# A change to a kernel

A Trainium2 kernel in raw Bass. Each change is traced through the code before it is run; then its result is given, and at the end why.

## The inputs

From the reference program:

~~~python
kernel_name = 'mk_gnn_resnorm_d2_gnn_r32_3a46ba'
~~~

The reference program's inputs, by name, type and shape:

~~~text
x: float32 [50000, 160]
src: int32 [25000]
dst: int32 [25000]
edge_attr_16: float32 [25000, 16]
edge_attr_4: float32 [25000, 4]
edge_attr_64: float32 [25000, 64]
node_vec1: float32 [50000, 1]
L0_gnn_lin1_ws: float32 [64, 64]
L0_gnn_lin1_wv: float32 [32, 32]
L0_gnn_fc_w1: float32 [64, 64]
L0_gnn_fc_w2: float32 [64, 224]
L0_gnn_sc_ws: float32 [64, 96]
L0_gnn_sc_wv: float32 [32, 32]
L0_gnn_lin2_ws: float32 [96, 96]
L0_gnn_lin2_wv: float32 [128, 32]
L1_gnn_Wfc1: float32 [16, 64]
L1_gnn_Wfc2: float32 [64, 192]
L1_gnn_Wsc0: float32 [64, 64]
L1_gnn_Wsc1: float32 [32, 32]
L1_gnn_Wl1_0: float32 [64, 64]
L1_gnn_Wl1_1: float32 [32, 32]
L1_gnn_Wl2_s: float32 [96, 64]
L1_gnn_Wl2_v: float32 [96, 32]
L1_gnn_Wa: float32 [96, 1]
~~~

## The kernel

This version passes the check below. Parts that the changes do not touch are left out, as marked.

~~~python
import math
import numpy as np
import concourse.bass as bass
from concourse import mybir
from contextlib import ExitStack
F32 = mybir.dt.float32
I32 = mybir.dt.int32
ALU = mybir.AluOpType
ACT = mybir.ActivationFunctionType
P = 128
N, E = 50000, 25000
S, V = 64, 32
D = S + 3 * V
M = S + 2 * V
PAIR = 2 * P
NP = -(-E // PAIR)
T = 4
GROUP = T * P
NG = -(-N // GROUP)
N_PAD = NG * GROUP
ROWS = N_PAD + PAIR
H = 64
EPS = 1e-5
WARM = 6
LAYERS = [
    dict(R=64, W=224, SO=96, SG=96, ROW=192, cross=True),
    dict(R=16, W=192, SO=65, SG=64, ROW=162, cross=False),
]
PACK = [("fc1_0", 2 * H), ("fc1_1", 2 * H), ("fc2_0", 224), ("fc2_1", 384),
        ("lin1_m0", M), ("lin1_m1", M), ("lin1_z0", 2 * V), ("lin1_z1", 2 * V),
        ("mapA0", 128), ("mapA1", 97), ("mapB0", 96), ("mapB1", 96), ("mapC", 96),
# ... lines 32 to 36 left out
PACKED = at_
def wait_count(eng, sem, n):
    if not isinstance(n, int) or n > 0:
        eng.wait_ge(sem, n)
def run_stages(eng, base, count, depth, stages, unroll=4):
    assert (count - depth) % unroll == 0
    for k in range(base, base + depth):
        for lag, f in stages:
            if k - lag >= base:
                f(k - lag, k - lag - base, (k - lag) % unroll)
    with eng.Fori(base + depth, base + count - unroll + 1, unroll) as i:
        for r in range(unroll):
            for lag, f in stages:
                f(i + (r - lag), i + (r - lag - base), (base + depth + r - lag) % unroll)
    for k in range(base + count, base + count + depth):
        for lag, f in stages:
            if k - lag < base + count:
                f(k - lag, k - lag - base, (k - lag) % unroll)
def first_of(u, ring):
    return NG + (u - NG) % ring
def landed(j, turn, ring, per=16):
    return (j - turn) * (per // ring) + per
def stored(n, turn, per=16):
    return per * len(range(turn, n, 4))
RING = 8
SHARED = 7
def shared(m):
    return isinstance(m, int) and m >= NG - SHARED
def program(nc, A, out):
    ctx = ExitStack()
    with ctx:
        def sb(name, shape, dt=F32):
            return ctx.enter_context(nc.sbuf_tensor(name, shape, dt))
        def two(name, shape, dt=F32):
            return [sb(f"{name}{u}", shape, dt) for u in range(2)] * (RING // 2)
        def four(name, shape, dt=F32):
            return [sb(f"{name}{u}", shape, dt) for u in range(4)] * (RING // 4)
        def eight(name, shape, dt=F32):
            return [sb(f"{name}{u}", shape, dt) for u in range(RING)]
        def sem(name):
            return ctx.enter_context(nc.semaphore(name))
        def sem4(name):
            return [sem(f"{name}{u}") for u in range(4)] * (RING // 4)
        def dram(name, shape):
            return nc.dram_tensor(name, shape, F32, kind="Internal").ap()
        x1_rows = dram("x1_rows", (N_PAD, D))
        base_rows = dram("base_rows", (N_PAD, D))
        table = [dram(f"table{l}", (ROWS, LAYERS[l]["ROW"])) for l in range(2)]
        ident = sb("ident", [P, P])
        weights = sb("weights", [P, PACKED])
        def packed(name, rows=P):
            return weights[0:rows, PLACE[name]]
# ... lines 89 to 97 left out
        zeros = sb("zeros", [P, 16 * 192])
        earlier = sb("earlier", [P, PAIR])
# ... lines 100 to 107 left out
        to_spare = sb("to_spare", [P, NP * 2])
        a_all = sb("a_all", [P, NG, T])
        half_a = sb("half_a", [P, NG, T])
        src_all = sb("src_all", [P, NP * 2], I32)
        xg = [sb(f"xg{u}", [P, 2, D + 1]) for u in range(RING)]
        attrT = eight("attrT", [P, P])
        dst_row = four("dst_row", [P, PAIR], I32)
        xgT = two("xgT", [P, 3, P])
        xz = two("xz", [P, 2, V])
        hidT = two("hidT", [P, P])
        hs = two("hs", [P, 2, D + 2 * V])
        mid = two("mid", [P, 2, 352])
        midT = two("midT", [P, 6, P])
# ... lines 121 to 146 left out
        both = sb("both", [P, 2 * T, 2])
        minus_and_two = sb("minus_and_two", [P, 2, 2 * T])
        norm2 = [sb(f"norm{h}", [P, 2, 2 * T]) for h in range(RING // 2)]
        shift = [norm2[u // 2][:, 0, u % 2 * T:(u % 2 + 1) * T] for u in range(RING)]
        rstd = [norm2[u // 2][:, 1, u % 2 * T:(u % 2 + 1) * T] for u in range(RING)]
        y = four("y", [P, T, D])
        small2 = [sb(f"small{h}", [P, 4, 2, T]) for h in range(RING // 2)]
        W1 = LAYERS[1]["ROW"]
        tab1_2 = [w[:, :, 0:T * W1].rearrange("p g (t c) -> p g t c", c=W1) for w in tab2]
        tab1 = [tab1_2[u // 2][:, u % 2, :, :] for u in range(RING)]
        ps = ctx.enter_context(nc.psum_tensor("ps", [P, 8 * 512], F32))
        def bank(b, n=512):
            return ps[:, b * 512:b * 512 + n]
        xgT_ps = bank(0, 384).rearrange("p (k e) -> p k e", k=3)
# ... lines 161 to 167 left out
        def rows_of(b, n):
            return ps[:, b * 512:(b + 2) * 512].rearrange("p (t c) -> p t c", t=T)[:, :, 0:n]
# ... lines 170 to 175 left out
        s_w = sem("weights_loaded")
        s_all = sem("edge_arrays_loaded")
        s_fill = sem("weights_cleared")
        s_scaled = sem("weights_scaled")
        s_pconst = sem("pool_constants_made")
        s_step = sem("constants_step")
        s_zero = [sem(f"table{l}_zeroed") for l in range(2)]
        s_src = sem("src_loaded")
        s_attr = [sem(f"attr_loaded{u}") for u in range(RING)]
        s_attr0 = sem("attr_cleared")
        s_drow = sem4("dst_row_loaded")
        s_gather = [sem(f"rows_gathered{u}") for u in range(RING)]
        s_scat = sem4("sums_scattered")
        s_sptick = sem("sp_waited")
        s_atick = sem("act_waited")
        s_dtick = sem("dve_waited")
        s_xz = sem("z_gathered_together")
# ... lines 193 to 214 left out
        s_same = sem("same_dst_ready")
# ... lines 216 to 264 left out
        for l in range(2):
            SG = LAYERS[l]["SG"]
# ... lines 267 to 269 left out
        def planes(ap):
            return ap.rearrange("p t (i c) -> p t i c", c=V)
        block = ctx.enter_context(nc.Block())
        @block.sync
        def _(sp):
            sp.dma_start(src_all[:, :], A["src_col"]).then_inc(s_src, 16)
            sp.dma_start(weights[:, :], A["weights"]).then_inc(s_w, 16)
            sp.dma_start(dst_all[:, :], A["dst_col"]).then_inc(s_all, 16)
            sp.dma_start(attr_all[:, :, :].rearrange("p a b -> p (a b)"), A["attr6"]).then_inc(s_all, 16)
            sp.dma_start(a_all[:, :, :].rearrange("p g t -> p (g t)"), A["a_node"]).then_inc(s_all, 16)
            for l in range(2):
                base = l * NP
                def load_attr(j, m, u, early=False):
                    if l == 0 and isinstance(m, int) and 4 <= m < RING and not early:
                        return
                    wait_count(sp, s_hid, j - 7)
                    R2 = 2 * LAYERS[l]["R"]
                    sp.dma_start(attrT[u][0:R2, :], A[f"attrT{l}"][bass.ds(m, 1)].rearrange("a k e -> k (a e)")).then_inc(s_attr[u], 16)
                def load_dst_row(j, m, u):
                    wait_count(sp, s_same, j - 3)
                    sp.dma_start(dst_row[u][:, :], A["dst_row"][bass.ds(m, 1), :].partition_broadcast(P)).then_inc(s_drow[u], 16)
                def clear_table0(j, m, u):
                    if isinstance(m, int) and m == 3:
                        for k in range(4, RING):
                            load_attr(k, k, k, early=True)
                        sp.wait_ge(s_fill, 1)
                        W0 = LAYERS[0]["ROW"]
                        for k in range(25):
                            n = min(2048, ROWS - k * 2048)
                            sp.dma_start(table[0][k * 2048:k * 2048 + n, :].rearrange("(p r) c -> p (r c)", p=P),
                                         zeros[:, 0:n // P * W0]).then_inc(s_zero[0], 16)
                def clear_table1(j, m, u):
                    if not (isinstance(m, int) and m >= NP - 8):
                        sp.wait_ge(s_scat[u % 4], landed(j, u % 4, 4, 32))
                    sp.dma_start(table[1][bass.ds(m * GROUP, GROUP), :].rearrange("(p t) c -> p (t c)", t=T),
                                 zeros[:, 0:T * LAYERS[1]["ROW"]]).then_inc(s_zero[1], 16)
                def load_x1(g, m, u):
                    v = u % 4
                    wait_count(sp, s_bstore[v], landed(g - 4, first_of(v, 4), 4))
                    sp.sem_inc(s_sptick, 1)
                    sp.dma_start(x1g[v][:, :, :].rearrange("p t c -> p (t c)"),
                                 x1_rows[bass.ds(m * GROUP, GROUP), :].rearrange("(p t) c -> p (t c)", t=T)).then_inc(s_x1[v], 32)
                def store_base(g, m, u):
                    v = u % 4
                    sp.wait_ge(s_z1, 2 * (g + 1 - NG))
                    sp.dma_start(base_rows[bass.ds(m * GROUP, GROUP), :].rearrange("(p t) c -> p (t c)", t=T),
                                 x1g[v][:, :, :].rearrange("p t c -> p (t c)")).then_inc(s_bstore[v], 16)
                assert NP == NG
                if l == 1:
                    sp.wait_ge(s_attr0, 1)
                    for u in range(4):
                        sp.wait_ge(s_store[u], stored(NG, u))
                run_stages(sp, base, NP, 10, [(0, load_attr), (0, load_dst_row)] +
                           ([(0, clear_table0), (8, clear_table1)] if l == 0 else [(4, store_base), (0, load_x1)]), RING)
                W = LAYERS[l]["ROW"]
                def load_turned(g, m, u):
                    wait_count(sp, s_xb, g - 7)
                    sp.dma_start(xzT[u][:, :], A["xzT"][bass.ds(m, 1)].rearrange("a k n -> k (a n)")).then_inc(s_nxT[u], 16)
                def load_base(g, m, u):
                    wait_count(sp, s_res, g - 7)
                    sp.sem_inc(s_sptick, 1)
                    sp.dma_start(x1g[u][:, :, :].rearrange("p t c -> p (t c)"),
                                 base_rows[bass.ds(m * GROUP, GROUP), :].rearrange("(p t) c -> p (t c)", t=T)).then_inc(s_base[u], 16)
                def load_table(g, m, u):
                    if isinstance(m, int) and m == 0:
                        for v in range(4):
                            sp.wait_ge(s_scat[v], stored((l + 1) * NP, v, 32))
                    if l == 0:
                        wait_count(sp, s_f, g - 7)
                        sp.sem_inc(s_sptick, 1)
                    wait_count(sp, s_res if l else s_fhalf, g - 7)
                    sp.sem_inc(s_sptick, 1)
                    sp.dma_start(tab2[u // 2][:, u % 2, 0:T * W],
                                 table[l][bass.ds(m * GROUP, GROUP), :].rearrange("(p t) c -> p (t c)", t=T)).then_inc(s_nx[u], 16)
                def store_last():
                    to = x1_rows if l == 0 else out
                    for m in range(NG - SHARED, NG):
                        u = (l * NG + m) % RING
                        sp.wait_ge(s_y, l * NG + m + 1)
                        sp.wait_ge(s_yrest, SHARED * l + m - (NG - SHARED) + 1)
                        sp.dma_start(to[m * GROUP:(m + 1) * GROUP, :].rearrange("(p t) c -> p (t c)", t=T),
                                     y[u][:, :, :].rearrange("p t c -> p (t c)")).then_inc(s_store[u], 16)
                if l == 0:
                    run_stages(sp, 0, NG, 10, [(0, load_turned), (1, load_table)], RING)
                    store_last()
                    sp.dma_start(table[1][N_PAD:ROWS, :].rearrange("(p t) c -> p (t c)", p=P),
                                 zeros[:, 0:2 * LAYERS[1]["ROW"]]).then_inc(s_zero[1], 16)
                else:
                    for u in range(4):
                        sp.wait_ge(s_bstore[u], landed(2 * NG - 4 + (u - 2 * NG) % 4, first_of(u, 4), 4))
                    run_stages(sp, NG, NG, 10, [(0, load_base), (2, load_table)], RING)
                    store_last()
            for u in range(4):
                sp.wait_ge(s_store[u], stored(2 * NG, u))
        @block.gpsimd
        def _(pool):
# ... lines 366 to 368 left out
            nc.gpsimd.memset(minus_and_two[:, :, :], 2.0)
            nc.gpsimd.iota(spare_i[:, :, :], pattern=[[0, NP], [P, 2]], base=N_PAD, channel_multiplier=1).then_inc(s_step, 1)
            pool.wait_ge(s_step, 1)
            nc.gpsimd.affine_select(out=ident[:, :], in_=ident[:, :], compare_op=ALU.not_equal, fill=1.0,
                                    base=0, pattern=[[-1, P]], channel_multiplier=1)
# ... lines 374 to 376 left out
            for l in range(2):
                rows, width = (A["x_rows"], D + 1) if l == 0 else (x1_rows, D)
                def gather(j):
                    wait_count(pool, s_xgT, j - RING + 1)
                    if l == 0:
                        wait_count(pool, s_ea, j - RING + 1)
                    for t in range(2):
                        at = (j - l * NP) * 2 + t
                        pool.indirect_dma_start(
                            out=xg[j % RING][:, t, 0:width], out_offset=None, in_=rows,
                            in_offset=bass.IndirectOffsetOnAxis(ap=src_all[:, at:at + 1], axis=0)).then_inc(s_gather[j % RING], 16)
                def scatter(j):
                    pool.wait_ge(s_sumsb, j + 1)
                    if l == 0:
                        pool.wait_ge(s_row, j + 1)
                    if j > 0:
                        pool.wait_ge(s_scat[(j - 1) % 4], landed(j - 1, (j - 1) % 4, 4, 32))
                    if j == l * NP:
                        pool.wait_ge(s_zero[l], 16 * (25 if l == 0 else NG + 1))
                    W = LAYERS[l]["ROW"]
                    for t in range(2):
                        at = (j - l * NP) * 2 + t
                        pool.indirect_dma_start(
                            out=table[l], out_offset=bass.IndirectOffsetOnAxis(ap=row_all[:, at:at + 1], axis=0),
                            in_=sums[j % 4][:, t, 0:W], in_offset=None, compute_op=ALU.add).then_inc(s_scat[j % 4], 16)
                if l == 0:
                    pool.wait_ge(s_src, 16)
                else:
                    for u in range(4):
                        pool.wait_ge(s_store[u], stored(NG, u))
                for k in range(l * NP, (l + 1) * NP + RING):
                    if k < (l + 1) * NP:
                        gather(k)
                    if k - RING >= l * NP:
                        scatter(k - RING)
                def powers(g, m, u):
                    if u % 2 == 0:
                        return
                    h = u // 2
                    st = stats2[h][:, :, :, :].rearrange("p g t s -> p (g t) s")
                    tt, ts = nc.gpsimd.tensor_tensor, nc.gpsimd.tensor_scalar
                    pool.wait_ge(s_bn, g + 1)
                    tt(apart[:, :], st[:, :, 1], st[:, :, 4], ALU.subtract)
                    tt(both[:, :, :], st[:, :, 1:3], st[:, :, 4:6], ALU.add).then_inc(s_p1, 2)
                    pool.wait_ge(s_p1, g + 1)
                    tt(apart2[:, :], apart[:, :], apart[:, :], ALU.mult)
                    ts(var_in[:, :], both[:, :, 1], 4.0 / D, 4.0 * EPS, ALU.mult, ALU.add).then_inc(s_p2, 2)
                    ts(minus_and_two[:, 0, :], both[:, :, 0], -1.0, None, ALU.mult)
                    pool.wait_ge(s_p2, g + 1)
                    tt(var4[:, :], var_in[:, :], apart2[:, :], ALU.add).then_inc(s_p3, 2)
                    pool.wait_ge(s_p3, g + 1)
                    tt(half_rstd[:, :], var4[:, :], minus_half[:, :], ALU.pow).then_inc(s_rstd, 2)
                    pool.wait_ge(s_rstd, g + 1)
                    tt(norm2[h][:, :, :], minus_and_two[:, :, :], half_rstd[:, :].unsqueeze(1).to_broadcast([P, 2, 2 * T]),
                       ALU.mult).then_inc(s_shift, 2)
                def factor(g, m, u):
                    if u % 2 == 0:
                        return
                    tt = nc.gpsimd.tensor_tensor
                    h = u // 2
                    q = small2[h]
                    pool.wait_ge(s_q2, g + 1 - NG)
                    tt(q[:, 1, :, :], a_all[:, bass.ds(m - 1, 2), :], q[:, 1, :, :], ALU.mult).then_inc(s_q3, 2)
                    pool.wait_ge(s_q3, g + 1 - NG)
                    tt(q[:, 2, :, :], q[:, 1, :, :], tab1_2[h][:, :, :, 0], ALU.mult).then_inc(s_q4, 2)
                    pool.wait_ge(s_q4, g + 1 - NG)
                    tt(q[:, 3, :, :], q[:, 2, :, :], q[:, 1, :, :], ALU.mult).then_inc(s_q5, 2)
                def tanh_argument(g, m, u):
                    wait_count(pool, s_fhalf, g - 3)
                    pool.sem_inc(s_ptick, 1)
                    pool.wait_ge(s_added, g + 1)
                    pool.sem_inc(s_ptick, 1)
                    half = half_a[:, bass.ds(m, 1), :].rearrange("p g t -> p (g t)").unsqueeze(2).to_broadcast([P, T, V])
                    nc.gpsimd.tensor_tensor(gate[u][:, :, :], tab[u][:, :, S:96], half, ALU.mult).then_inc(s_arg, 1)
                def gated_half(g, m, u):
                    pool.wait_ge(s_scgate, g + 1)
                    pool.sem_inc(s_ptick, 1)
                    wait_count(pool, s_y, g - 7)
                    b = slice(T // 2, T)
                    nc.gpsimd.tensor_tensor(planes(res[u][:, b, S:D]), planes(tab[u][:, b, 96:192]),
                                            gate[u][:, b, :].unsqueeze(2).to_broadcast([P, T // 2, 3, V]), ALU.mult).then_inc(s_fhalf, 1)
# ... lines 458 to 460 left out
                    run_stages(pool, NG, NG, 10, [(0, factor), (5, powers)], RING)
        @block.tensor
        def _(pe):
            mm, turn = nc.tensor.matmul, nc.tensor.transpose
            pe.wait_ge(s_scaled, 1)
            pe.wait_ge(s_pconst, 1)
            for l in range(2):
                L = LAYERS[l]
                SO, R2 = L["SO"], 2 * L["R"]
                def turn_x(j, m, u):
                    pe.wait_ge(s_gather[u], landed(j, u, RING, 32))
                    pe.wait_ge(s_xz, j + 1)
                    wait_count(pe, s_xgTsb, j)
                    for t in range(2):
                        turn(xgT_ps[:, t, :], xg[u][:, t, 0:M], ident[:, :])
                    turn(xgT_ps[0:2 * V, 2, :], xz[u][:, :, :], ident[:, :]).then_inc(s_xgT, 1)
                def hidden(j, m, u):
                    pe.wait_ge(s_attr[u], landed(j, u, RING))
                    wait_count(pe, s_hidsb, j)
                    mm(hidT_ps, fc1[l][:, :], attrT[u][:, :], start=True, stop=True).then_inc(s_hid, 1)
                def first_map(j, m, u):
                    pe.wait_ge(s_xgTsb, j + 1)
                    wait_count(pe, s_hs, j)
                    pe.wait_ge(s_hidsb, j + 1)
                    for t in range(2):
                        mm(h_ps[:, t, 0:M], xgT[u][:, t, :], lin1_m[l][:, :], start=True, stop=True)
                    mm(h_ps[:, :, M:D], xgT[u][:, 2, :], lin1_z[l][:, :], start=True, stop=True).then_inc(s_h, 1)
                def edge_weights(j, m, u):
                    wait_count(pe, s_mid, j)
                    if l == 0:
                        for t in range(2):
                            q = slice(t * H, (t + 1) * H)
                            last = mm(w_ps[0][:, t, :], hidT[u][q, :], fc2[0][q, :], start=True, stop=True)
                    else:
                        last = mm(w_ps[1].rearrange("p t c -> p (t c)"), hidT[u][:, :], fc2[1][:, :], start=True, stop=True)
                    last.then_inc(s_wd, 1)
                def turn_mid(j, m, u):
                    pe.wait_ge(s_mid, j + 1)
                    wait_count(pe, s_midTsb, j)
                    for c in range(2):
                        for t in range(2):
                            last = turn(midT_ps[:, 2 * c + t, :], mid[u][:, t, c * P:(c + 1) * P], ident[:, :])
                    if L["cross"]:
                        for t in range(2):
                            last = turn(midT_ps[0:96, 4 + t, :], mid[u][:, t, 256:352], ident[:, :])
                    last.then_inc(s_midT, 1)
# ... lines 507 to 518 left out
                    last.then_inc(s_o, 1)
                def sum_pair(j, m, u):
                    pe.wait_ge(s_ms, j + 1)
                    pe.wait_ge(s_mv, j + 1)
                    pe.wait_ge(s_same, j + 1)
                    wait_count(pe, s_sumsb, j)
                    mm(sum_ps[l][:, 0, :], same0[u][:, :], msg[l][u][:, 0, :], start=True, stop=False)
                    mm(sum_ps[l][:, 0, :], same1[u][:, 0:P], msg[l][u][:, 1, :], start=False, stop=True)
                    mm(sum_ps[l][:, 1, :], same1[u][:, P:PAIR], msg[l][u][:, 1, :], start=True, stop=True).then_inc(s_sum, 1)
                def turn1(g, b, u):
                    v = u % 4
                    pe.wait_ge(s_x1[v], landed(g, first_of(v, 4), 4, 32))
                    pe.wait_ge(s_x1z, g + 1 - NG)
                    wait_count(pe, s_nTsb, 2 * (g - NG) + b)
                    for t in range(2):
                        last = turn(x1T_ps[:, t * P:(t + 1) * P], x1g[v][:, 2 * b + t, 0:M], ident[:, :])
                    if b == 0:
                        last = turn(z1T_ps, x1z[v][:, :, :], ident[:, :])
                    last.then_inc(s_nT, 1)
                def nodes1(g, b, u):
                    v = u % 4
                    pe.wait_ge(s_nTsb, 2 * (g - NG) + b + 1)
                    wait_count(pe, s_z1, 2 * (g - NG) + b)
                    for t in range(2):
                        q = slice((2 * b + t) * P, (2 * b + t + 1) * P)
                        mm(n1_ps[:, t, 0:M], xT[v][:, q], self_m[1][:, :], start=True, stop=True)
                    mm(n1_ps[:, :, M:D], z1T[v][:, :], self_z[1][:, b * 2 * V:(b + 1) * 2 * V], start=True, stop=True).then_inc(s_n1, 1)
                def turn1a(g, m, u):
                    turn1(g, 0, u)
                def turn1b(g, m, u):
                    turn1(g, 1, u)
                def nodes1a(g, m, u):
                    nodes1(g, 0, u)
                def nodes1b(g, m, u):
                    nodes1(g, 1, u)
# ... lines 554 to 565 left out
                def nodes0(g, m, u):
                    pe.wait_ge(s_nxT[u], landed(g, u, RING))
                    wait_count(pe, s_added, g - 1)
                    o = n0_ps[u]
                    for t in range(T):
                        mm(o[:, t, 0:160], xT[u][:, t * P:(t + 1) * P], self_m[0][:, :], start=True, stop=True)
                    for b in range(2):
                        last = mm(o[:, 2 * b:2 * b + 2, 160:192], zT[u][:, :], self_z[0][:, b * 2 * V:(b + 1) * 2 * V],
                                  start=True, stop=True)
                    last.then_inc(s_np, 1)
                def turn_back(g, m, u):
                    wait_count(pe, s_res, g - 1)
                    for t in range(T):
                        turn(x0_ps[u][:, t, 0:M], xT[u][:, t * P:(t + 1) * P], ident[:, :])
                    for b in range(2):
                        q = slice(b * 2 * V, (b + 1) * 2 * V)
                        last = turn(x0_ps[u][:, 2 * b:2 * b + 2, M:D], zT[u][q, :], ident[q, q])
                    last.then_inc(s_xb, 1)
                if l == 0:
                    pe.wait_ge(s_sumsb, NP)
                    for _ in range(WARM):
                        mm(ps[:, 0:512], ident[:, :], zeros[:, 0:512], start=True, stop=True)
                    run_stages(pe, 0, NG, 10, [(0, nodes0), (3, turn_back)], RING)
        @block.scalar
        def _(act):
            copy = nc.scalar.copy
            for l in range(2):
                L = LAYERS[l]
                SO, W = L["SO"], L["ROW"]
                def copy_h(j, m, u):
                    act.wait_ge(s_h, j + 1)
                    if not (isinstance(j, int) and j == (l + 1) * NP - 1):
                        act.wait_ge(s_hid, j + 2)
                    wait_count(act, s_mid, j - 1)
                    copy(hs[u][:, :, 0:D], h_ps[:, :, :])
                    copy(hs[u][:, :, D:D + 2 * V], h_ps[:, :, S:S + 2 * V]).then_inc(s_hs, 1)
                def hidden_act(j, m, u):
                    act.wait_ge(s_hid, j + 1)
                    wait_count(act, s_wd, j - 1)
                    nc.scalar.activation(hidT[u][:, :], hidT_ps, ACT.Silu).then_inc(s_hidsb, 1)
                def copy_z(j, m, u):
                    act.wait_ge(s_gather[u], landed(j, u, RING, 32))
                    wait_count(act, s_xgT, j - 1)
                    copy(xz[u][:, :, :], xg[u][:, :, M:D]).then_inc(s_xz, 1)
                def copy_xT(j, m, u):
                    act.wait_ge(s_xgT, j + 1)
                    wait_count(act, s_h, j - 1)
                    copy(xgT[u][:, 0:2, :], xgT_ps[:, 0:2, :])
                    copy(xgT[u][0:2 * V, 2, :], xgT_ps[0:2 * V, 2, :]).then_inc(s_xgTsb, 1)
                def copy_message(j, m, u):
                    act.wait_ge(s_o, j + 1)
                    wait_count(act, s_sum, j - 1)
                    copy(msg[l][u][:, :, 0:SO], o_ps[l][:, :, 0:SO]).then_inc(s_ms, 1)
                def copy_midT(j, m, u):
                    act.wait_ge(s_midT, j + 1)
                    wait_count(act, s_o, j - 1)
                    last = copy(midT[u][:, 0:4, :], midT_ps[:, 0:4, :])
                    if L["cross"]:
                        last = copy(midT[u][0:96, 4:6, :], midT_ps[0:96, 4:6, :])
                    last.then_inc(s_midTsb, 1)
                def copy_sums(j, m, u):
                    act.wait_ge(s_sum, j + 1)
                    wait_count(act, s_scat[u % 4], landed(j - 4, u % 4, 4, 32))
                    copy(sums[u][:, :, 0:W], sum_ps[l][:, :, :]).then_inc(s_sumsb, 1)
                def copy_z1(g, m, u):
                    v = u % 4
                    act.wait_ge(s_x1[v], landed(g, first_of(v, 4), 4, 32))
                    wait_count(act, s_nT, 2 * (g - 1 - NG))
                    copy(x1z[v][:, :, :], x1g[v][:, :, M:D]).then_inc(s_x1z, 1)
                def copy_nT(g, b, u):
                    v = u % 4
                    act.wait_ge(s_nT, 2 * (g - NG) + b + 1)
                    wait_count(act, s_n1, 2 * (g - NG - 3) + b)
                    last = copy(xT[v][:, 2 * b * P:2 * (b + 1) * P], x1T_ps)
                    if b == 0:
                        last = copy(z1T[v][:, :], z1T_ps)
                    last.then_inc(s_nTsb, 1)
                def copy_nTa(g, m, u):
                    copy_nT(g, 0, u)
                def copy_nTb(g, m, u):
                    copy_nT(g, 1, u)
# ... lines 647 to 653 left out
                def gates(g, m, u):
                    act.wait_ge(s_added, g + 1)
                    wait_count(act, s_y, g - 7)
                    for t in range(T):
                        a = a_all[:, bass.ds(m, 1), t:t + 1].rearrange("p g t -> p (g t)")
                        last = nc.scalar.activation(res[u][:, t, 0:S], tab[u][:, t, 0:S], ACT.Silu, scale=a)
                    last.then_inc(s_silu, 1)
                    act.wait_ge(s_arg, g + 1)
                    nc.scalar.activation(gate[u][:, :, :], gate[u][:, :, :], ACT.Tanh).then_inc(s_gate, 1)
                def normalise(g, m, u):
                    act.wait_ge(s_shift, g + 1)
                    wait_count(act, s_store[u], landed(g - 4, u % 4, 4))
                    for t in range(T // 2 if shared(m) else T):
                        last = nc.scalar.activation(y[u][:, t, :], res[u][:, t, :], ACT.Identity,
                                                    scale=rstd[u][:, t:t + 1], bias=shift[u][:, t:t + 1])
                    last.then_inc(s_y, 1)
                def store(g, m, u):
                    if shared(m):
                        return
                    act.wait_ge(s_y, g + 1)
                    act.sem_inc(s_atick, 1)
                    to = x1_rows if l == 0 else out
                    act.dma_start(to[bass.ds(m * GROUP, GROUP), :].rearrange("(p t) c -> p (t c)", t=T),
                                  y[u][:, :, :].rearrange("p t c -> p (t c)")).then_inc(s_store[u], 16)
                run_stages(act, l * NG, NG, 10 if l else 18, ([(8, normalise), (9, store), (0, gates)] if l == 0 else [(9, store), (8, normalise)]), RING)
        @block.vector
        def _(dve):
            tt, stt = nc.vector.tensor_tensor, nc.vector.scalar_tensor_tensor
            nc.vector.memset(zeros[:, :], 0.0).then_inc(s_fill, 1)
            for u in range(2):
                nc.vector.memset(xgT[u][:, :, :], 0.0)
# ... lines 685 to 690 left out
            dve.wait_ge(s_pconst, 1)
            nc.vector.tensor_scalar(half_a[:, :, :], a_all[:, :, :], 0.5, None, ALU.mult).then_inc(s_half, 1)
            nc.vector.tensor_copy(dst_f[:, :], dst_all[:, :]).then_inc(s_dstf, 1)
            dve.wait_ge(s_dstf, 1)
            tt(to_spare[:, :], spare_row[:, :, :].rearrange("p j t -> p (j t)"), dst_f[:, :], ALU.subtract).then_inc(s_tsp, 1)
            dve.wait_ge(s_tsp, 1)
            for l in range(2):
                L = LAYERS[l]
                SO = L["SO"]
                def scale_attr(j, m, u):
                    dve.wait_ge(s_gather[u], landed(j, u, RING, 32))
                    at = bass.ds(m * 2, 2)
                    a = xg[u][:, :, D:D + 1].to_broadcast([P, 2, 6])
                    tt(ea_all[:, at, :], attr_all[:, at, :], a, ALU.mult).then_inc(s_ea, 1)
                def products(j, m, u):
# ... lines 706 to 711 left out
                    def comp(k):
                        return ea_all[:, bass.ds(m * 2, 2), k:k + 3].unsqueeze(3).to_broadcast([P, 2, 3, V])
                    def e0(t):
                        return ea_all[:, bass.ds(m * 2 + t, 1), 0:1].rearrange("p a b -> p (a b)")
# ... lines 716 to 726 left out
                    dve.wait_ge(s_dot1, j + 1)
                    tt(dot[u][:, :, :], dot[u][:, :, :], prod[u][:, :, 2 * V:3 * V], ALU.add).then_inc(s_dot2, 1)
                    if L["cross"]:
                        tt(crossA[u][:, :, :], crossA[u][:, :, :], crossB[u][:, :, :], ALU.subtract).then_inc(s_cross, 1)
# ... lines 731 to 740 left out
                def message_vectors(j, m, u):
                    dve.wait_ge(s_ms, j + 1)
                    wait_count(dve, s_sum, j - 1)
                    e1 = ea_all[:, bass.ds(m * 2, 2), 1:4].unsqueeze(3).to_broadcast([P, 2, 3, V])
                    p32 = o_ps[l][:, :, SO + 3 * V:SO + 4 * V].unsqueeze(2).to_broadcast([P, 2, 3, V])
                    tt(planes(pe1[u][:, :, :]), p32, e1, ALU.mult).then_inc(s_pe1, 1)
                def message_sum(j, m, u):
                    dve.wait_ge(s_pe1, j + 1)
                    tt(msg[l][u][:, :, SO:SO + 3 * V], pe1[u][:, :, :], o_ps[l][:, :, SO:SO + 3 * V], ALU.add).then_inc(s_mv, 1)
                def compare(j, m, u):
                    dve.wait_ge(s_drow[u], landed(j, u % 4, 4))
                    wait_count(dve, s_sum, j - 3)
                    def dst(t):
                        return dst_f[:, bass.ds(m * 2 + t, 1)]
                    nc.vector.tensor_scalar(same0[u][:, :], dst_row[u][:, 0:P], dst(0), None, ALU.is_equal)
                    nc.vector.tensor_scalar(same1[u][:, :], dst_row[u][:, :], dst(1), None, ALU.is_equal).then_inc(s_same, 1)
                def mark_later(j, m, u):
                    dve.wait_ge(s_same, j + 1)
                    dve.sem_inc(s_dtick, 1)
                    ttr = nc.vector.tensor_tensor_reduce
                    ttr(out=junk[:, 0:P], in0=same0[u][:, :], in1=earlier[:, P:PAIR], scale=1.0, scalar=0.0,
                        op0=ALU.mult, op1=ALU.max, accum_out=is_later[u][:, 0:1])
                    ttr(out=junk[:, P:], in0=same1[u][:, :], in1=earlier[:, :], scale=1.0, scalar=0.0,
                        op0=ALU.mult, op1=ALU.max, accum_out=is_later[u][:, 1:2]).then_inc(s_later, 1)
                def step_rows(j, m, u):
                    dve.wait_ge(s_later, j + 1)
                    tt(step[u][:, :], is_later[u][:, :], to_spare[:, bass.ds(m * 2, 2)], ALU.mult).then_inc(s_stepd, 1)
                def choose_rows(j, m, u):
                    dve.wait_ge(s_stepd, j + 1)
                    at = bass.ds(m * 2, 2)
                    tt(row_all[:, at], step[u][:, :], dst_f[:, at], ALU.add).then_inc(s_row, 1)
                def add_self(g, m, b, u):
                    v = u % 4
                    dve.wait_ge(s_n1, 2 * (g - NG) + b + 1)
                    for t in range(2):
                        a = a_all[:, bass.ds(m, 1), 2 * b + t:2 * b + t + 1].rearrange("p g t -> p (g t)")
                        last = stt(x1g[v][:, 2 * b + t, :], n1_ps[:, t, :], a, x1g[v][:, 2 * b + t, :], ALU.mult, ALU.add)
                    last.then_inc(s_z1, 1)
                def add_self_a(g, m, u):
                    add_self(g, m, 0, u)
                def add_self_b(g, m, u):
                    add_self(g, m, 1, u)
# ... lines 783 to 794 left out
                def add_table(g, m, u):
                    dve.wait_ge(s_np, g + 1)
                    dve.wait_ge(s_nx[u], landed(g, u, RING))
                    tt(tab[u][:, :, :], n0_ps[u], tab[u][:, :, :], ALU.add).then_inc(s_added, 1)
                def scale_gates(g, m, u):
                    dve.wait_ge(s_gate, g + 1)
                    half = half_a[:, bass.ds(m, 1), :].rearrange("p g t -> p (g t)").unsqueeze(2).to_broadcast([P, T, V])
                    stt(gate[u][:, :, :], gate[u][:, :, :], 1.0, half, ALU.add, ALU.mult).then_inc(s_scgate, 1)
                def gated0(g, m, u):
                    dve.wait_ge(s_scgate, g + 1)
                    wait_count(dve, s_y, g - 7)
                    a = slice(0, T // 2)
                    tt(planes(res[u][:, a, S:D]), planes(tab[u][:, a, 96:192]),
                       gate[u][:, a, :].unsqueeze(2).to_broadcast([P, T // 2, 3, V]), ALU.mult).then_inc(s_f, 1)
                def residual0(g, m, u):
                    dve.wait_ge(s_f, g + 1)
                    dve.sem_inc(s_dtick, 1)
                    dve.wait_ge(s_fhalf, g + 1)
                    dve.sem_inc(s_dtick, 1)
                    dve.wait_ge(s_xb, g + 1)
                    dve.wait_ge(s_silu, g + 1)
                    tt(res[u][:, :, :], res[u][:, :, :], x0_ps[u], ALU.add).then_inc(s_res, 1)
                def normalise_rest(g, m, u):
                    if shared(m):
                        dve.wait_ge(s_shift, g + 1)
                        dve.wait_ge(s_store[u], landed(g - 4, u % 4, 4))
                        for t in range(T // 2, T):
                            last = nc.vector.tensor_scalar(y[u][:, t, :], res[u][:, t, :], rstd[u][:, t:t + 1], shift[u][:, t:t + 1],
                                                           ALU.mult, ALU.add)
                        last.then_inc(s_yrest, 1)
                def mean_factor(g, m, u):
                    if u % 2 == 0:
                        return
                    h = u // 2
                    q = small2[h]
                    for v in (u - 1, u):
                        dve.wait_ge(s_nx[v], landed(g + v - u, v, RING))
                    nc.vector.tensor_scalar(q[:, 0, :, :], tab1_2[h][:, :, :, 161], 1.0, None, ALU.max).then_inc(s_q1, 2)
                    dve.wait_ge(s_q1, g + 1 - NG)
                    nc.vector.reciprocal(q[:, 1, :, :], q[:, 0, :, :]).then_inc(s_q2, 2)
                def table_row1(g, m, u):
                    dve.wait_ge(s_base[u], landed(g, first_of(u, RING), RING))
                    dve.wait_ge(s_q5, g + 1 - NG)
                    wait_count(dve, s_y, g - 7)
                    for t in range(T):
                        last = stt(res[u][:, t, :], tab1[u][:, t, 1:161], small2[u // 2][:, 3, u % 2, t:t + 1], x1g[u][:, t, :],
                                   ALU.mult, ALU.add)
                    last.then_inc(s_res, 1)
                def stats_of(g, m, u):
                    dve.wait_ge(s_res, g + 1)
                    wait_count(dve, s_shift, g - 6 - u % 2)
                    for t in range(T):
                        last = nc.vector.bn_stats(stats[u][:, t, :], res[u][:, t, :])
                    last.then_inc(s_bn, 1)
# ... lines 849 to 852 left out
def weights_of(g):
    w = np.zeros((P, PACKED), np.float32)
    def put(name, row, col, block):
        at = PLACE[name].start + col
        w[row:row + block.shape[0], at:at + block.shape[1]] = block
    for l, (w1, w2, l1s, l1v, scs, scv) in enumerate([
            ("L0_gnn_fc_w1", "L0_gnn_fc_w2", "L0_gnn_lin1_ws", "L0_gnn_lin1_wv", "L0_gnn_sc_ws", "L0_gnn_sc_wv"),
            ("L1_gnn_Wfc1", "L1_gnn_Wfc2", "L1_gnn_Wl1_0", "L1_gnn_Wl1_1", "L1_gnn_Wsc0", "L1_gnn_Wsc1")]):
        R, SG, SO = LAYERS[l]["R"], LAYERS[l]["SG"], LAYERS[l]["SO"]
# ... lines 862 to 882 left out
def kernel(**inputs):
# ... lines 884 to 893 left out
    def edges(v, fill=0):
        p = np.full((NP * PAIR,) + v.shape[1:], fill, v.dtype)
        p[:E] = v
        return p.reshape((NP, 2, P) + v.shape[1:])
# ... lines 898 to 913 left out
    aps = {k[3:]: nc.dram_tensor(k, v.shape, mybir.dt.from_np(v.dtype), kind="ExternalInput").ap()
           for k, v in arrays.items()}
    out = nc.dram_tensor("out_rows", (N_PAD, D), F32, kind="ExternalOutput").ap()
# ... lines 917 to 921 left out
~~~

## The check

Each version is built for the chip and then run in the instruction-level simulator with its race detector on. The run must end, and the outputs must be finite and agree with the reference within bounds. A version can fail by a data race, a semaphore race, a deadlock, NaN or inf, wrong values, a read of memory that it has not written, or a refusal by the build. The simulator fills memory that was never written with NaN and refuses most reads of bytes that still belong to an earlier tile.

## Change 1, to the kernel above

~~~diff
--- before.py
+++ after.py
@@ -22,6 +22,12 @@
 H = 64
 EPS = 1e-5
 WARM = 6
+CHUNK = 2048
+SHIFT = 11
+NCLEAR = -(-N_PAD // CHUNK)
+FLY = 4
+BOUND = 16
+EARLY = 15
 LAYERS = [
     dict(R=64, W=224, SO=96, SG=96, ROW=192, cross=True),
     dict(R=16, W=192, SO=65, SG=64, ROW=162, cross=False),
@@ -111,7 +117,6 @@
         src_all = sb("src_all", [P, NP * 2], I32)
         xg = [sb(f"xg{u}", [P, 2, D + 1]) for u in range(RING)]
         attrT = eight("attrT", [P, P])
-        dst_row = four("dst_row", [P, PAIR], I32)
         xgT = two("xgT", [P, 3, P])
         xz = two("xz", [P, 2, V])
         hidT = two("hidT", [P, P])
@@ -150,6 +155,13 @@
         shift = [norm2[u // 2][:, 0, u % 2 * T:(u % 2 + 1) * T] for u in range(RING)]
         rstd = [norm2[u // 2][:, 1, u % 2 * T:(u % 2 + 1) * T] for u in range(RING)]
         y = four("y", [P, T, D])
+        drow4 = [sb(f"dst_row{u}", [P, PAIR], I32) for u in range(4)]
+        dst_row = drow4 + [w.rearrange("p t d -> p (t d)")[:, 0:PAIR].bitcast(I32) for w in y[0:4]]
+        dst_pair = sb("dst_pair", [NP, PAIR], I32)
+        last_dst = sb("last_dst", [NP, 1])
+        last_row = sb("last_row", [1, NP], I32)
+        chunk_of = sb("chunk_of", [1, NP], I32)
+        cleared_need = sb("cleared_need", [1, NP], I32)
         small2 = [sb(f"small{h}", [P, 4, 2, T]) for h in range(RING // 2)]
         W1 = LAYERS[1]["ROW"]
         tab1_2 = [w[:, :, 0:T * W1].rearrange("p g (t c) -> p g t c", c=W1) for w in tab2]
@@ -179,11 +191,20 @@
         s_scaled = sem("weights_scaled")
         s_pconst = sem("pool_constants_made")
         s_step = sem("constants_step")
-        s_zero = [sem(f"table{l}_zeroed") for l in range(2)]
+        s_zero0 = [sem(f"table0_zeroed{u}") for u in range(4)]
+        s_zero1 = sem("table1_zeroed")
+        s_zspare = sem("spare_rows0_zeroed")
+        s_cleared = sem("table0_chunks_cleared")
+        s_pairs = sem("dst_by_pairs_loaded")
+        s_last = sem("last_dst_of_pairs")
+        s_lastT = sem("last_dst_turned")
+        s_need1 = sem("last_dst_as_integer")
+        s_need2 = sem("chunk_of_last_dst")
+        s_need = sem("chunks_needed")
         s_src = sem("src_loaded")
         s_attr = [sem(f"attr_loaded{u}") for u in range(RING)]
         s_attr0 = sem("attr_cleared")
-        s_drow = sem4("dst_row_loaded")
+        s_drow = [sem(f"dst_row_loaded{u}") for u in range(RING)]
         s_gather = [sem(f"rows_gathered{u}") for u in range(RING)]
         s_scat = sem4("sums_scattered")
         s_sptick = sem("sp_waited")
@@ -274,35 +295,48 @@
         def _(sp):
             sp.dma_start(src_all[:, :], A["src_col"]).then_inc(s_src, 16)
             sp.dma_start(weights[:, :], A["weights"]).then_inc(s_w, 16)
+            sp.dma_start(dst_pair[:, :], A["dst_row"]).then_inc(s_pairs, 16)
             sp.dma_start(dst_all[:, :], A["dst_col"]).then_inc(s_all, 16)
             sp.dma_start(attr_all[:, :, :].rearrange("p a b -> p (a b)"), A["attr6"]).then_inc(s_all, 16)
             sp.dma_start(a_all[:, :, :].rearrange("p g t -> p (g t)"), A["a_node"]).then_inc(s_all, 16)
             for l in range(2):
                 base = l * NP
                 def load_attr(j, m, u, early=False):
-                    if l == 0 and isinstance(m, int) and 4 <= m < RING and not early:
+                    if l == 0 and isinstance(m, int) and m < EARLY and not early:
                         return
                     wait_count(sp, s_hid, j - 7)
                     R2 = 2 * LAYERS[l]["R"]
                     sp.dma_start(attrT[u][0:R2, :], A[f"attrT{l}"][bass.ds(m, 1)].rearrange("a k e -> k (a e)")).then_inc(s_attr[u], 16)
-                def load_dst_row(j, m, u):
-                    wait_count(sp, s_same, j - 3)
+                def load_dst_row(j, m, u, early=False):
+                    if l == 0 and isinstance(m, int) and m < EARLY and not early:
+                        return
+                    wait_count(sp, s_same, j - 7)
                     sp.dma_start(dst_row[u][:, :], A["dst_row"][bass.ds(m, 1), :].partition_broadcast(P)).then_inc(s_drow[u], 16)
-                def clear_table0(j, m, u):
-                    if isinstance(m, int) and m == 3:
-                        for k in range(4, RING):
-                            load_attr(k, k, k, early=True)
-                        sp.wait_ge(s_fill, 1)
-                        W0 = LAYERS[0]["ROW"]
-                        for k in range(25):
-                            n = min(2048, ROWS - k * 2048)
-                            sp.dma_start(table[0][k * 2048:k * 2048 + n, :].rearrange("(p r) c -> p (r c)", p=P),
-                                         zeros[:, 0:n // P * W0]).then_inc(s_zero[0], 16)
+                def clear_chunk(k):
+                    n = min(CHUNK, N_PAD - k * CHUNK)
+                    sp.dma_start(table[0][k * CHUNK:k * CHUNK + n, :].rearrange("(p r) c -> p (r c)", p=P),
+                                 zeros[:, 0:n // P * LAYERS[0]["ROW"]]).then_inc(s_zero0[k % 4], 16)
+                def clear_table0():
+                    sp.wait_ge(s_fill, 1)
+                    sp.dma_start(table[0][N_PAD:ROWS, :].rearrange("(p t) c -> p (t c)", p=P),
+                                 zeros[:, 0:2 * LAYERS[0]["ROW"]]).then_inc(s_zspare, 16)
+                    for k in range(NCLEAR):
+                        if k >= FLY:
+                            sp.wait_ge(s_zero0[(k - FLY) % 4], 16 * ((k - FLY) // 4 + 1))
+                            sp.sem_inc(s_cleared, 1)
+                        clear_chunk(k)
+                        if k >= 4 and k % 2 == 0 and 8 + (k - 4) // 2 < EARLY:
+                            j = 8 + (k - 4) // 2
+                            load_attr(j, j, j % RING, early=True)
+                            load_dst_row(j, j, j % RING, early=True)
+                    for k in range(NCLEAR - FLY, NCLEAR):
+                        sp.wait_ge(s_zero0[k % 4], 16 * (k // 4 + 1))
+                        sp.sem_inc(s_cleared, 1)
                 def clear_table1(j, m, u):
                     if not (isinstance(m, int) and m >= NP - 8):
                         sp.wait_ge(s_scat[u % 4], landed(j, u % 4, 4, 32))
                     sp.dma_start(table[1][bass.ds(m * GROUP, GROUP), :].rearrange("(p t) c -> p (t c)", t=T),
-                                 zeros[:, 0:T * LAYERS[1]["ROW"]]).then_inc(s_zero[1], 16)
+                                 zeros[:, 0:T * LAYERS[1]["ROW"]]).then_inc(s_zero1, 16)
                 def load_x1(g, m, u):
                     v = u % 4
                     wait_count(sp, s_bstore[v], landed(g - 4, first_of(v, 4), 4))
@@ -315,12 +349,14 @@
                     sp.dma_start(base_rows[bass.ds(m * GROUP, GROUP), :].rearrange("(p t) c -> p (t c)", t=T),
                                  x1g[v][:, :, :].rearrange("p t c -> p (t c)")).then_inc(s_bstore[v], 16)
                 assert NP == NG
-                if l == 1:
+                if l == 0:
+                    clear_table0()
+                else:
                     sp.wait_ge(s_attr0, 1)
                     for u in range(4):
                         sp.wait_ge(s_store[u], stored(NG, u))
-                run_stages(sp, base, NP, 10, [(0, load_attr), (0, load_dst_row)] +
-                           ([(0, clear_table0), (8, clear_table1)] if l == 0 else [(4, store_base), (0, load_x1)]), RING)
+                run_stages(sp, base, NP, 18 if l == 0 else 10, [(0, load_attr), (0, load_dst_row)] +
+                           ([(8, clear_table1)] if l == 0 else [(4, store_base), (0, load_x1)]), RING)
                 W = LAYERS[l]["ROW"]
                 def load_turned(g, m, u):
                     wait_count(sp, s_xb, g - 7)
@@ -353,7 +389,7 @@
                     run_stages(sp, 0, NG, 10, [(0, load_turned), (1, load_table)], RING)
                     store_last()
                     sp.dma_start(table[1][N_PAD:ROWS, :].rearrange("(p t) c -> p (t c)", p=P),
-                                 zeros[:, 0:2 * LAYERS[1]["ROW"]]).then_inc(s_zero[1], 16)
+                                 zeros[:, 0:2 * LAYERS[1]["ROW"]]).then_inc(s_zero1, 16)
                 else:
                     for u in range(4):
                         sp.wait_ge(s_bstore[u], landed(2 * NG - 4 + (u - 2 * NG) % 4, first_of(u, 4), 4))
@@ -391,8 +427,14 @@
                         pool.wait_ge(s_row, j + 1)
                     if j > 0:
                         pool.wait_ge(s_scat[(j - 1) % 4], landed(j - 1, (j - 1) % 4, 4, 32))
-                    if j == l * NP:
-                        pool.wait_ge(s_zero[l], 16 * (25 if l == 0 else NG + 1))
+                    if j == 0:
+                        pool.wait_ge(s_zspare, 16)
+                    if l == 0 and j < BOUND:
+                        pool.wait_ge(s_cleared, need[j])
+                    if l == 0 and j == BOUND:
+                        pool.wait_ge(s_cleared, NCLEAR)
+                    if j == NP:
+                        pool.wait_ge(s_zero1, 16 * (NG + 1))
                     W = LAYERS[l]["ROW"]
                     for t in range(2):
                         at = (j - l * NP) * 2 + t
@@ -404,7 +446,11 @@
                 else:
                     for u in range(4):
                         pool.wait_ge(s_store[u], stored(NG, u))
+                need = []
                 for k in range(l * NP, (l + 1) * NP + RING):
+                    if k == RING:
+                        pool.wait_ge(s_need, 1)
+                        need = [pool.value_load(cleared_need[0:1, j:j + 1], min_val=1, max_val=NCLEAR) for j in range(BOUND)]
                     if k < (l + 1) * NP:
                         gather(k)
                     if k - RING >= l * NP:
@@ -464,6 +510,8 @@
             mm, turn = nc.tensor.matmul, nc.tensor.transpose
             pe.wait_ge(s_scaled, 1)
             pe.wait_ge(s_pconst, 1)
+            pe.wait_ge(s_last, 1)
+            turn(bank(7)[0:1, 0:NP], last_dst[:, :], ident[0:NP, 0:NP]).then_inc(s_lastT, 1)
             for l in range(2):
                 L = LAYERS[l]
                 SO, R2 = L["SO"], 2 * L["R"]
@@ -522,6 +570,8 @@
                     pe.wait_ge(s_mv, j + 1)
                     pe.wait_ge(s_same, j + 1)
                     wait_count(pe, s_sumsb, j)
+                    if isinstance(j, int) and j == 0:
+                        pe.wait_ge(s_need1, 1)
                     mm(sum_ps[l][:, 0, :], same0[u][:, :], msg[l][u][:, 0, :], start=True, stop=False)
                     mm(sum_ps[l][:, 0, :], same1[u][:, 0:P], msg[l][u][:, 1, :], start=False, stop=True)
                     mm(sum_ps[l][:, 1, :], same1[u][:, P:PAIR], msg[l][u][:, 1, :], start=True, stop=True).then_inc(s_sum, 1)
@@ -589,6 +639,10 @@
         @block.scalar
         def _(act):
             copy = nc.scalar.copy
+            for u in range(RING):
+                act.dma_start(attrT[u][0:2 * LAYERS[0]["R"], :],
+                              A["attrT0"][u:u + 1].rearrange("a k e -> k (a e)")).then_inc(s_attr[u], 16)
+                act.dma_start(dst_row[u][:, :], A["dst_row"][u:u + 1, :].partition_broadcast(P)).then_inc(s_drow[u], 16)
             for l in range(2):
                 L = LAYERS[l]
                 SO, W = L["SO"], L["ROW"]
@@ -694,6 +748,14 @@
             dve.wait_ge(s_dstf, 1)
             tt(to_spare[:, :], spare_row[:, :, :].rearrange("p j t -> p (j t)"), dst_f[:, :], ALU.subtract).then_inc(s_tsp, 1)
             dve.wait_ge(s_tsp, 1)
+            dve.wait_ge(s_pairs, 16)
+            nc.vector.tensor_reduce(last_dst[:, :], dst_pair[:, :], mybir.AxisListType.X, ALU.max).then_inc(s_last, 1)
+            dve.wait_ge(s_lastT, 1)
+            nc.vector.tensor_copy(last_row[:, :], bank(7)[0:1, 0:NP]).then_inc(s_need1, 1)
+            dve.wait_ge(s_need1, 1)
+            nc.vector.tensor_scalar(chunk_of[:, :], last_row[:, :], SHIFT, None, ALU.arith_shift_right).then_inc(s_need2, 1)
+            dve.wait_ge(s_need2, 1)
+            nc.vector.tensor_scalar(cleared_need[:, :], chunk_of[:, :], 1, None, ALU.add).then_inc(s_need, 1)
             for l in range(2):
                 L = LAYERS[l]
                 SO = L["SO"]
@@ -748,7 +810,7 @@
                     dve.wait_ge(s_pe1, j + 1)
                     tt(msg[l][u][:, :, SO:SO + 3 * V], pe1[u][:, :, :], o_ps[l][:, :, SO:SO + 3 * V], ALU.add).then_inc(s_mv, 1)
                 def compare(j, m, u):
-                    dve.wait_ge(s_drow[u], landed(j, u % 4, 4))
+                    dve.wait_ge(s_drow[u], landed(j, u, RING))
                     wait_count(dve, s_sum, j - 3)
                     def dst(t):
                         return dst_f[:, bass.ds(m * 2 + t, 1)]
~~~

### Trace

**Step 1: the hunks in order.**
- Constants: `CHUNK`=2048, `SHIFT`=11, `NCLEAR`=ceil(50176/2048)=25, `FLY`=4, `BOUND`=16, `EARLY`=15.
- `dst_row` grows from 4 to 8 slots. Slots 4..7 are int32 views of `y[0..3]`. New tiles are `dst_pair`, `last_dst`, `last_row`, `chunk_of` and `cleared_need`.
- Semaphores: `s_zero` splits into `s_zero0[4]`, `s_zero1` and `s_zspare`; `s_cleared`, `s_pairs`, `s_last`, `s_lastT`, `s_need1`, `s_need2` and `s_need` are added; `s_drow` becomes eight.
- SP: loads `dst_pair`; clears table 0 in chunks before the pipeline with early loads for 8..14; depth becomes 18 in layer 0.
- Pool: scatter gates change, and 16 `value_load` calls are added.
- PE: one transpose into bank 7 and a guard in `sum_pair`.
- ACT: 16 DMAs for slots 0..7.
- DVE: a reduce, copy, shift and add; `compare` uses `landed(j, u, RING)`.

**Step 2: chunk clearing.** NP=NG=98, N_PAD=50176, ROWS=50432. Chunk 0 covers rows 0..2047, using 16*192 columns of `zeros`, its exact width. Chunk 24 has 1024 rows, hence 8*192 columns. The spare 256 rows use 2*192 columns. Everything is covered.
At k=4 SP waits `s_zero0[0]`>=16 and raises `s_cleared` to 1. At k=24 it waits `s_zero0[0]`>=96, which is chunks 0,4,..,20. The tail k=21..24 waits 96, 96, 96 and 112. Increments total 21+4=25. Each semaphore has one DMA in flight, so a full multiple of 16 means that chunk landed, as the Trainium skill's DMA page requires. `s_cleared`=c therefore means chunks 0..c-1 are down.

**Step 3: does `need[j]` cover what scatter j touches?** `row_all` holds either the dst or a spare row. The highest dst of the pair gives chunk dst>>11, and need is that plus 1. Dst 2047 gives 1 and dst 2048 gives 2. Every smaller dst lies in an earlier chunk, so sorting is not needed for safety. Spare rows are gated by `s_zspare` at j=0. Pool issues later scatters after that wait, and j=16 waits for 25. Bytes touched are cleared in every case. The scatter names all of `table[0]` as output; whether the race detector uses actual indices is not shown. By real bytes there is no conflict.

**Step 4: computing need.** `dst_pair` is [98,256], matching `A["dst_row"][ds(m,1), :]`, guarded by `s_pairs`. The reduce writes [98,1] fp32. Values up to 50000 are exact below 2^24. The transpose has K=98 with `ident[0:98,0:98]` and writes [1,98] to bank 7, after `s_pconst` and `s_last`. DVE copies it to int32, shifts, adds 1, with a wait between each: `s_lastT`, `s_need1`, `s_need2`. That closes the same-engine read hazard the Trainium skill describes for VectorE. The range is 1..25, inside the bounds of `value_load`. Pool waits `s_need` at k=8, before scatter(0). In layer 1 k starts at 98, so nothing reloads, and `need` is guarded by `l == 0`.

**Step 5: bank 7.** Who else writes it in layer 0? The bank table is left out. The guard in `sum_pair`, `pe.wait_ge(s_need1, 1)` at j=0, fits `sum_ps` living there. Seven other banks suit xgT, hid, h, w, midT (768 floats, two) and o. On the printed lines the DVE read finishes before the first sum; the rest cannot be settled here.

**Step 6: does the preamble deadlock?** DVE waits `s_lastT`; PE waits `s_scaled`, `s_pconst`, `s_last`. `s_last` comes from DVE before that wait. `s_pconst` is already awaited earlier on DVE. The producer of `s_scaled` is in lines left out. Pool reaches k=8 after gathers 0..7, none of which waits on need. No cycle is printed.

**Step 7: does SP stall the clears?** At k=4 SP needs `s_hid`>=1 and `s_same`>=1; ACT supplied slots 0..7. At k=16, j=14 needs `s_hid`>=7 and `s_same`>=7. Suppose need[0]=25, so scatter 0 is held. `copy_sums(4)` waits for scatter 0, but `s_sum` can still reach 4. `compare(6)` needs only `s_sum`>=3. gather(8) precedes scatter(0), so inputs 0..8 exist. hidden(6) must precede both turn_x(9), whose gather(9) is behind the held scatter(0), and sum_pair(5) on PE, which holds because hidden(6) stands at k=6 and they stand at k=9 and k=10. After k=16 no edge wait blocks the clears. Ordinary sorted inputs give small needs, easier still.

**Step 8: slots of attr and dst_row.** Slot 0: ACT loads 0, SP loads 8 after `s_hid`>=1 and `s_same`>=1. hidden(0) and compare(0) had waited for the ACT DMAs, so increments are ordered across the two issuers. Slot 7: j=15 waits `s_same`>=8. The prologue covers k=0..17 and skips m<15; 15, 16 and 17 load normally; (98-18)%8=0. Layer 1 j=98: u=2, `landed`=96*2+16=208, while slot 2 received 2,10,..,90, 12 loads=192, plus 16. It matches.

**Step 9: sharing with y.** `y` is [P,640] per slot and the view takes 256 words, 4-byte aligned. Layer 0: `normalise(0)` waits `s_shift`, fed by `s_bn`, which DVE raises after all compares; each compare had waited for its load. Layer 1 loads follow SP's waits on `s_store[u]`>=`stored(NG, u)` for all four, so every y store has landed. Layer 1's y writes again follow `s_bn`. ACT's first loads precede any y write. No overlap.

**Step 10: layer-0 pacing and table 1.** `clear_table1(0)` runs at k=8 and waits `s_scat[0]`>=32. load(15) follows `clear_table1(6)`, the same relation as before. Clears 90..97 fall in the epilogue, where m is an int. `s_zero1` receives 98+1 DMAs and is awaited at 16*99. The removed wait on `s_zero[0]` is replaced by the `s_zspare` and `s_cleared` gates.

**Step 11: build rules.** Added SBUF is about 2.2 KiB per partition; a total cannot be formed. Semaphores grow by 15. `wait_ge` with a runtime value is already used in the loops. Sixteen live Pool registers and the positional order of `tensor_reduce` arguments cannot be checked; the Trainium skill does not say.

**Step 12: weighing.** No fault is established. The riskiest new access is the scatter into a table still being cleared; it is closed by `pool.wait_ge(s_cleared, need[j])` with ordered counts. Residual risks are detector granularity, the bank 7 tenant and builder limits. The version is expected to pass.

Verdict before the run: it passes the check (chance of passing: 71 in 100).

### Result

The version passed the check. It also gave the right result on a Trainium2 chip.

## Why change 1 passed

A near version failed with a data race:

~~~text
RaceCondition: Single-core race (core 0)
WRITE(table0) without proper synchronization with prior op WRITE(table0) that updates sums_scattered3 to 16, but this WRITE only waited on sums_scattered3 >= 0. Both are SDMA packets (numbered per (queue, engine) ring, over the whole run, in the order their producers registered them): prior is packet #30 on SWDGE queue 0 (qPoolDynamic) engine 1; current is packets on HWDGE queue of SP (qSPDynamicHW) engines 0,1,2,3,4,5,6,7,8,9,10,11,12,13,14,15 (#44 on engine 0): different DMA queues, and nothing but a waited semaphore orders packets across queues. Remedy: wait the earlier DMA's semaphore befo [cut]
[cut]
~~~

From that version to this one:

~~~diff
--- before.py
+++ after.py
@@ -25,5 +25,5 @@
 CHUNK = 2048
 SHIFT = 11
-NCLEAR = -(-ROWS // CHUNK)
+NCLEAR = -(-N_PAD // CHUNK)
 FLY = 4
 BOUND = 16
@@ -194,4 +194,5 @@
         s_zero0 = [sem(f"table0_zeroed{u}") for u in range(4)]
         s_zero1 = sem("table1_zeroed")
+        s_zspare = sem("spare_rows0_zeroed")
         s_cleared = sem("table0_chunks_cleared")
         s_pairs = sem("dst_by_pairs_loaded")
@@ -313,9 +314,11 @@
                     sp.dma_start(dst_row[u][:, :], A["dst_row"][bass.ds(m, 1), :].partition_broadcast(P)).then_inc(s_drow[u], 16)
                 def clear_chunk(k):
-                    n = min(CHUNK, ROWS - k * CHUNK)
+                    n = min(CHUNK, N_PAD - k * CHUNK)
                     sp.dma_start(table[0][k * CHUNK:k * CHUNK + n, :].rearrange("(p r) c -> p (r c)", p=P),
                                  zeros[:, 0:n // P * LAYERS[0]["ROW"]]).then_inc(s_zero0[k % 4], 16)
                 def clear_table0():
                     sp.wait_ge(s_fill, 1)
+                    sp.dma_start(table[0][N_PAD:ROWS, :].rearrange("(p t) c -> p (t c)", p=P),
+                                 zeros[:, 0:2 * LAYERS[0]["ROW"]]).then_inc(s_zspare, 16)
                     for k in range(NCLEAR):
                         if k >= FLY:
@@ -425,4 +428,6 @@
                     if j > 0:
                         pool.wait_ge(s_scat[(j - 1) % 4], landed(j - 1, (j - 1) % 4, 4, 32))
+                    if j == 0:
+                        pool.wait_ge(s_zspare, 16)
                     if l == 0 and j < BOUND:
                         pool.wait_ge(s_cleared, need[j])
~~~

The easiest place to break is a scatter into `table0` while SP is still clearing it. `row_all` sends an edge either to its dst row or to a spare row in N_PAD..ROWS, that is 50176..50431. `need[j]` comes only from the largest dst of the pair, so it says nothing about spare rows. Two lines close that gap: the spare rows are cleared first, by their own DMA on `s_zspare`, and `pool.wait_ge(s_zspare, 16)` stands at j == 0, before every scatter on the Pool queue. For dst rows, `pool.wait_ge(s_cleared, need[j])` with need = (max dst >> 11) + 1 suffices.

The near version used `NCLEAR = -(-ROWS // CHUNK)`, also 25, and its last chunk covered rows 49152..50431, spare rows included. A pair with small dst values passed its gate and could add into spare rows that chunk 24 had yet to zero. The message shows this kind of pair: a Pool scatter write that raises `sums_scattered3` to 16, then an SP write to `table0` that waited for no scatter. The prior write is the first DMA of scatter 3, the only one that raises that semaphore to 16. The message does not name the SP write, but the repair changes only how the spare rows are cleared and awaited, and in the near version chunk 24 alone clears them.

The rule is in the message and in the Trainium skill's DMA page: DMAs on different queues are ordered only by a waited completion semaphore. The original kernel waited for all 25 clears before its first scatter.

The trace in hindsight. The forecast was right. Step 3 decided it: it split targets into dst rows and spare rows and gave each its gate, and step 2 proved the counts. One phrase in step 3 is false: "Every smaller dst lies in an earlier chunk". It lies in the same chunk or an earlier one (2048 and 2049 share chunk 1); the gate still covers it. The other numbers recount correctly, 15 added semaphores and 208 at j=98 included. Step 5's list of bank tenants was a guess over left-out lines; the pass and the chip result show no harm there. The doubts in steps 11 and 12 about sixteen Pool registers, the `tensor_reduce` arguments and detector granularity are settled for this version.

To carry over. When one wait for a whole cleared buffer is split into per-chunk waits keyed on a computed index, list every row the consumer can write, overflow or spare rows included, and check that each has its own waited clear.
